# A change to a kernel

A Trainium2 kernel in raw Bass. Each change is traced through the code before it is run; then its result is given, and at the end why.

## The inputs

From the reference program:

~~~python
kernel_name = 'mk_macaron_d1_jaxref_r8_41a1f5'
~~~

The reference program's inputs, by name, type and shape:

~~~text
L0_attn_hidden_states: float32 [2, 512, 256]
L0_attn_Wq: float32 [256, 2048]
L0_attn_Wk: float32 [256, 2048]
L0_attn_Wv: float32 [256, 2048]
L0_attn_conv_q: float32 [4, 1, 2048]
L0_attn_conv_k: float32 [4, 1, 2048]
L0_attn_conv_v: float32 [4, 1, 2048]
L0_attn_Wb: float32 [256, 16]
L0_attn_Wfa: float32 [256, 128]
L0_attn_Wfb: float32 [128, 2048]
L0_attn_Wga: float32 [256, 128]
L0_attn_Wgb: float32 [128, 2048]
L0_attn_A_log: float32 [1, 1, 16, 1]
L0_attn_dt_bias: float32 [2048]
L0_attn_rms_scale: float32 [128]
L0_attn_Wo: float32 [2048, 256]
L0_ffn_W_base: float32 [256, 256]
L0_ffn_b_base: float32 [256]
L0_ffn_A_s: float32 [256, 16]
L0_ffn_B_s: float32 [16, 256]
L0_ffn_A_r: float32 [6, 256, 16]
L0_ffn_B_r: float32 [6, 16, 256]
L0_ffn_W_router: float32 [256, 6]
L0_ffn_b_router: float32 [6]
~~~

## The kernel

This version passes the check below. Parts that the changes do not touch are left out, as marked.

~~~python
from contextlib import ExitStack
import numpy as np
import concourse.bass as bass
from concourse import mybir
ALU = mybir.AluOpType
ACT = mybir.ActivationFunctionType
F32 = mybir.dt.float32
U8 = mybir.dt.uint8
AX = mybir.AxisListType
ds = bass.ds
P = 128
B, S, HID = 2, 512, 256
H, D = 16, 128
TAPS = 4
E, R, TOP = 6, 16, 2
T = B * S
C = 64
QUARTER = P // 4
NCH = S // C
KT = HID // P
G = 4
NG = H // G
UN = G * P
HU = UN // 2
LEVELS = [1 << l for l in range(C.bit_length() - 1)]
NL = len(LEVELS)
LN_EXP = "natural_log_exp_and_others"
SILU_TANH = "silu_and_others"
EPS_L2, EPS_RMS, EPS_LN = 1e-6, 1e-5, 1e-5
SCALE = float(D) ** -0.5
SOFT_MAX = 40.0
RW = (1 + E) * R
NROW = RW + 1
DT = 3 * TAPS
ITEMS = G * B
HALF = NCH // 2
UC = G * C
HC = UC // 2
TT0, NMAT0, AQ0 = 0, 1, NL + 1
L_BANK = (7, 3, 0, 0, 6, 1)
Y_BANK = (None, 3, 4, 1, 5, 4)
TM_BANK = (None, 0, 3, 4, 5)
TT_BANK = (None, None, None, None, None, 2)
T0_BANK, DG_BANK, KT_BANK, VR_BANK, U_BANK, O_BANK, OT_BANK, WO_BANK = 0, 2, 6, 7, 3, 0, 4, 6
Q_BANK, K_BANK, NN_BANK, V_BANK, F_BANK, GT_BANK = 1, 5, 6, 7, 2, 4
FRONT_BANKS = (0, 3, 4)
TURN_BANKS = ((0, 2), (1, 3)), ((0, 2), FRONT_BANKS[0:2]), ((1, 2), (0, 4))
LOW_BANKS = (4, 5), (3, 5)
HW_BANKS = (6, 7), (7, 6)
S_BANK = 6
NCK = NG * NCH
PW = S // 2
def build(nc, a, out):
    ctx = ExitStack()
    with ctx:
        def sb(name, shape):
            return ctx.enter_context(nc.sbuf_tensor(name, shape, F32))
        def sems(names):
            return [ctx.enter_context(nc.semaphore(x)) for x in names.split()]
        psum = ctx.enter_context(nc.psum_tensor("psum", [P, 8, 512], F32))
# ... lines 61 to 64 left out
        masks = ctx.enter_context(nc.sbuf_tensor("masks", [P, NL, HU], U8))
# ... lines 66 to 74 left out
        pad = sb("pad", [P, 3, B, TAPS - 1 + PW])
# ... lines 76 to 122 left out
        beta_rows = nc.dram_tensor("beta_rows", (NG * NCH, UN), F32, kind="Internal").ap()
# ... lines 124 to 141 left out
        low_done, low_copied, beta_done, beta_exp, beta_ready, beta_turned, beta_copied = sems("low_done low_copied beta_done beta_exp beta_ready beta_turned beta_copied")
# ... lines 143 to 149 left out
        conv0_done, conv1_done, conv2_done, conv3_done, dec_ready, decayed1 = sems(
            "conv0_done conv1_done conv2_done conv3_done dec_ready decayed1")
        decayed2, decayed3, decayed5, diag_done, diag_ready, f_done = sems(
            "decayed2 decayed3 decayed5 diag_done diag_ready f_done")
        gate_done, history_in, history_out, k_done, k_norm_ready, k_normed = sems(
            "gate_done history_in history_out k_done k_norm_ready k_normed")
        k_squared, kb_ready, kept0, kept1, kept2, kept4 = sems(
            "k_squared kb_ready kept0 kept1 kept2 kept4")
        kept5, kq_ready, kraw_ready, kst_done, kst_ready, level0_done = sems(
            "kept5 kq_ready kraw_ready kst_done kst_ready level0_done")
        level1_done, level2_done, level3_done, level4_done, level5_done, natural1_done = sems(
            "level1_done level2_done level3_done level4_done level5_done natural1_done")
        natural1_ready, natural2_done, natural2_ready, natural3_done, natural3_ready, natural4_done = sems(
            "natural1_ready natural2_done natural2_ready natural3_done natural3_ready natural4_done")
        natural4_ready, norm_done, norm_ln, o_done, og_ready, on_ready = sems(
            "natural4_ready norm_done norm_ln o_done og_ready on_ready")
        os_done, osq_ready, ot_done, ot_ready, q_done, q_norm_ready = sems(
            "os_done osq_ready ot_done ot_ready q_done q_norm_ready")
        q_normed, qraw_ready, r_done, rms_ready, s_done, sdec_ready = sems(
            "q_normed qraw_ready r_done rms_ready s_done sdec_ready")
        sp_ready, state_ready, summed2, summed3, summed4, summed5 = sems(
            "sp_ready state_ready summed2 summed3 summed4 summed5")
        t0_done, t0_ready, totals1_ready, totals2_ready, turned1_done, turned1_ready = sems(
            "t0_done t0_ready totals1_ready totals2_ready turned1_done turned1_ready")
        turned2_done, turned2_ready, turned3_done, turned3_ready, turned4_done, turned4_ready = sems(
            "turned2_done turned2_ready turned3_done turned3_ready turned4_done turned4_ready")
        turned5_done, turned5_ready, turned_cleared, u_done, us_ready, v_conv2_done = sems(
            "turned5_done turned5_ready turned_cleared u_done us_ready v_conv2_done")
        v_conv3_done, v_copied, v_done, v_tapped, vs_ready, wo_done = sems(
            "v_conv3_done v_copied v_done v_tapped vs_ready wo_done")
        x_added, y1_done, y2_done, y3_done, y4_done, y5_done = sems(
            "x_added y1_done y2_done y3_done y4_done y5_done")
        z_clipped, z_exp, z_ln = sems(
            "z_clipped z_exp z_ln")
        block = ctx.enter_context(nc.Block())
        def tiles_of(i):
            return slice(i * HALF, (i + 1) * HALF)
        def normed(f, k):
            if f == 2 and k == 0:
                return early_hn
            return hn[:, tiles_of(k)]
        def by_batch(ap):
            return [ap[b].rearrange("(c i) d -> i c d", i=C) for b in range(B)]
        def chunk(buf, c):
            return buf[:, :, :, ds(c * C, C)]
        def gbi(ap):
            return ap.rearrange("p (g b i) -> p g b i", g=G, b=B)
        def gbi2(ap):
            return ap.rearrange("p a (m i) -> p a m i", i=C)
        def half_low(ap, h):
            return ap[:, :, h * PW:(h + 1) * PW]
        def two(ap):
            return ap.rearrange("p (b s) -> p b s", b=B)
        def head_of(i):
            return i // (2 * G) * G + i % G
        def half_of(ap, i):
            h = i // G % 2
            return ap[:, :, h * PW:(h + 1) * PW]
        def piece(t, i):
            return half_of(qkv[:, t, i % G], i)
        def tap_weight(t, tap, i):
            return chan[:, t * TAPS + tap, head_of(i):head_of(i) + 1]
        def totals(l):
            return (tots[l].rearrange("p (n t) -> p n t", t=2)[:, :, i] for i in range(2))
        def first_pairs(ap):
            pairs_of = ap.rearrange("p g b (n t) -> p (g b) n t", t=2)
            return (pairs_of[:, :, :, i] for i in range(2))
        def spread_pair(ap):
            return ap.rearrange("p (a g) b i -> p a (g b) i", a=1).broadcast_to((P, 2, G * B, C))
        def gd(ap):
            return ap.rearrange("p (g d) -> p g d", g=G)
        def half(ap, h, upper):
            if len(ap.shape) == 3:
                return ap.rearrange("p a (n t) -> p a n t", t=2 * h)[:, :, :, upper * h:upper * h + h]
            return ap.rearrange("p (n t) -> p n t", t=2 * h)[:, :, upper * h:upper * h + h]
        def blocks(ap, h):
            return ap.rearrange("p (n t) -> p n t", t=h)
        def unit(ap, u):
            return ap[:, u * P:(u + 1) * P]
        def rows(b):
            return slice(b * C, (b + 1) * C)
        def cell(ap, b, u):
            return ap[b * C:(b + 1) * C, u * C:(u + 1) * C]
        def quarter(b, j):
            return slice(b * C + j * QUARTER, b * C + (j + 1) * QUARTER)
        def block_of(ap, b, u, j):
            return ap[quarter(b, j), u * C + j * QUARTER:u * C + (j + 1) * QUARTER]
        def tokens(b, u):
            return slice(u * P + b * C, u * P + (b + 1) * C)
        def pair(first, second):
            return pairs[:, first:second + 1:second - first]
        def spread(ap, n):
            return ap.rearrange("p (m o) -> p m o", o=1).broadcast_to((ap.shape[0], ap.shape[1], n))
        N_FFN = 8 + KT - 1
        N_SMALL = 6
        N_LOW = 3
        @block.sync
        def _(eng):
# ... lines 248 to 251 left out
            for dst, src in (
# ... lines 253 to 260 left out
                    (w_base[:, :, :], a["W_base"].rearrange("(k p) r -> p k r", p=P))):
                eng.dma_start(dst, src).then_inc(in_ffn, 16)
            TH = TAPS * H
            for dst, src in (
# ... lines 265 to 269 left out
                    (negA[:, :], a["A_log"].rearrange("a b h c -> (a b c) h").broadcast_to((P, H)))):
                eng.dma_start(dst, src).then_inc(in_small, 16)
            for dst, src in ((wfa, a["Wfa"]), (wga, a["Wga"]), (wbeta, a["Wb"])):
                eng.dma_start(dst, src.rearrange("(k p) r -> p k r", p=P)).then_inc(in_low, 16)
            def head_weights(g, hh):
                cols = ds((g * G + hh) * D, D)
                for i, w in enumerate(("Wq", "Wk", "Wv")):
                    eng.dma_start(gw[:, i, :, hh * D:(hh + 1) * D],
                                  a[w].rearrange("(k p) r -> p k r", p=P)[:, :, cols]).then_inc(in_w[hh], 16)
                eng.dma_start(gfb[:, hh * D:(hh + 1) * D], a["Wfb"][:, cols]).then_inc(in_w[hh], 16)
            def gate_weights(g):
                eng.dma_start(ggb[:, g % 2], a["Wgb"][:, ds(g * G * D, G * D)]).then_inc(in_gate[g % 2], 16)
            def output_weights(g):
                eng.dma_start(gwo[:, g % 2],
                              a["Wo"].rearrange("(h p) n -> p h n", p=P)[:, ds(g * G, G), :]).then_inc(in_wo[g % 2], 16)
# ... lines 285 to 294 left out
            for n in range(NCK):
# ... lines 296 to 302 left out
                if c == G and 1 <= g < NG - 1:
                    eng.wait_ge(gate_done, NCH * g)
                    gate_weights(g + 1)
                    eng.wait_ge(wo_done, NCH * g)
                    output_weights(g + 1)
            for i in range(2):
# ... lines 309 to 313 left out
        def move_hT(f, kt, i):
            src = bank[TURN_BANKS[f][i][kt]]
            if f == 1:
                return (hT[:, kt].rearrange("p (b c i) -> p c b i", b=B, c=NCH)[:, tiles_of(i)],
                        src[:, :].rearrange("p (c b i) -> p c b i", b=B, c=HALF))
            return hT[:, kt, i * 512:(i + 1) * 512], src[:, :]
        def base_of(j, c):
            return bank[TURN_BANKS[2 * j][c // HALF][c % HALF // 2]][:, (c % 2) * HID:(c % 2 + 1) * HID]
        @block.gpsimd
        def _(eng):
# ... lines 324 to 337 left out
            for b in range(B):
# ... lines 339 to 341 left out
                eng.wait_ge(pool_chain, 3 + b)
            def level_mask(l, base, step, mult):
                h = LEVELS[l]
                v = fmasks[:, l, :].rearrange("p (n t) -> p n t", t=h)
                return eng.affine_select(out=v, in_=v, compare_op=ALU.is_ge, fill=0.0, base=base,
                                         pattern=[[step, P // (2 * h)], [0, h]], channel_multiplier=mult)
# ... lines 348 to 372 left out
            def after(sem, count):
                if count > 0:
                    eng.wait_ge(sem, min(count, NCK))
            def block_totals(p, l, first=None):
                if l:
                    lower, upper = totals(l)
                    return eng.tensor_tensor(tots[l + 1], lower, upper, ALU.mult)
                lower, upper = first_pairs(first)
                return eng.tensor_tensor(tots[1].rearrange("p (m n) -> p m n", m=G * B), lower, upper, ALU.mult)
            def clear_turned(p):
                for b in range(B):
                    last = eng.memset(tt[quarter(b, 1), p, :].rearrange("p (u i) -> p u i", i=C)[:, :, 0:QUARTER], 0.0)
                return last
            def history_in_of(i):
                if i // G % 2:
                    return eng.tensor_copy(pad[:, :, :, 0:TAPS - 1], hist[:, i % G])
                return eng.memset(pad[:, :, :, 0:TAPS - 1], 0.0)
            def slot(t):
                p, q = t % 2, 1 - t % 2
                im4 = t + 4
                nm1 = t + 1
                n0 = t
                n2 = t - 2
                if 0 <= n2 < NCK:
                    after(totals2_ready, n2 + 2)
                    after(rms_ready, n2 + 0)
                    after(history_in, n2 + 6)
                    after(history_out, n2 + 6)
                    after(totals1_ready, n2 + 3)
                    after(turned4_ready, n2 + 1)
                    clear_turned(p).then_inc(turned_cleared, 1)
                if 0 <= n0 < NCK:
                    after(turned_cleared, n0 - 1)
                    after(decayed2, n0)
                    after(totals1_ready, n0 + 1)
                    block_totals(p, 1).then_inc(totals2_ready, 1)
                if 0 <= n2 < NCK:
                    after(turned_cleared, n2 + 1)
                    after(osq_ready, n2 + 1)
                    eng.tensor_tensor(ssq[:, 1], ssq[:, 0], eps_sum[:, :], ALU.add).then_inc(rms_chain, 1)
                    eng.wait_ge(rms_chain, n2 + 1)
                    eng.tensor_tensor(ssq[:, 2], ssq[:, 1], mhalf[:, :], ALU.pow).then_inc(rms_ready, 1)
                if 0 <= im4 < NCK:
                    after(turned_cleared, im4 - 5)
                    if im4 <= 5:
                        after(v_conv3_done, im4)
                    history_in_of(im4).then_inc(history_in, 1)
                    after(turned_cleared, im4 - 5)
                    after(history_in, im4 + 1)
                    if im4 <= 5:
                        after(k_normed, im4 + 1)
                    if im4 <= 5:
                        after(v_copied, im4 + 1)
                    eng.tensor_copy(hist[:, im4 % G], pad[:, :, :, PW:]).then_inc(history_out, 1)
                if 0 <= nm1 < NCK:
                    after(turned_cleared, nm1 - 2)
                    if nm1 >= 29:
                        after(decayed1, nm1)
                    after(dec_ready, nm1 + 4)
                    block_totals(q, 0, chunk(dec, nm1 % NCH)).then_inc(totals1_ready, 1)
            def early_inverse():
                eng.wait_ge(turned_cleared, NCK - 2)
                eng.wait_ge(early_squared, 1)
                eng.tensor_tensor(st[:, 3, tiles_of(0)], st[:, 2, tiles_of(0)], eps_ln[:, :], ALU.add).then_inc(pool_chain, 1)
                eng.wait_ge(pool_chain, 10)
                eng.tensor_tensor(st[:, 4, tiles_of(0)], st[:, 3, tiles_of(0)], mhalf[:, 0:HALF], ALU.pow).then_inc(ln_rstd, 1)
# ... lines 439 to 445 left out
        def _(eng):
            chain = [0]
            def link(ins):
                chain[0] += 1
                ins.then_inc(act_chain, 1)
                eng.wait_ge(act_chain, chain[0])
            def ln_scales(f, k):
                i = tiles_of(k)
                eng.wait_ge(ln_centred, 2 * f + k + 1)
                for c in range(k * HALF, (k + 1) * HALF):
                    last = eng.activation(junk[:, c], hn[:, c], ACT.Square, accum_out=st[:, 2, c:c + 1])
                link(last)
                link(eng.activation(st[:, 3, i], st[:, 2, i], ACT.Ln, bias=eps[:, 1:2], scale=1.0 / HID))
                eng.activation(st[:, 4, i], st[:, 3, i], ACT.Exp, scale=-0.5).then_inc(ln_rstd, 1)
            def ln_move(f, i):
                eng.wait_ge(ln_tr, 4 * f + 2 * i + 1)
                eng.activation(*move_hT(f, 0, i), ACT.Copy).then_inc(hT_act, 1)
            def ffn_exponent(j, i):
                eng.wait_ge(f_sub, 2 * j + i + 1)
                eng.activation(gt[:, tiles_of(i), :], lg[:, tiles_of(i), :], ACT.Exp).then_inc(f_exp, 1)
            def ffn_move(j, i):
                eng.wait_ge(f_hwT, 2 * j + i + 1)
                eng.activation(hwT[:, tiles_of(i), :].rearrange("p c t -> p (c t)"),
                               bank[HW_BANKS[j][i]][0:NROW, :], ACT.Copy).then_inc(f_hwTs, 1)
            eng.preload_act_table_set(LN_EXP)
            eng.wait_ge(ident_ready, 1)
# ... lines 472 to 485 left out
            def decay_low(h):
                eng.wait_ge(low_done, 1 + 2 * h)
                eng.activation(half_low(two(faT[:, :]), h), two(bank[FRONT_BANKS[2]]), ACT.Copy).then_inc(low_copied, 1)
            def gate_low(h):
                eng.wait_ge(low_done, 2 + 2 * h)
                eng.activation(gaT[:, tiles_of(h), :, :], bank[FRONT_BANKS[h]][:, :].rearrange("p (b c i) -> p c b i", b=B, i=C),
                               ACT.Copy).then_inc(low_copied, 1)
            def beta_exponent():
                eng.wait_ge(beta_done, 1)
                eng.activation(btok[:, :, :].rearrange("p c h -> p (c h)"), bank[FRONT_BANKS[2]][:, 0:NCH * H], ACT.Exp,
                               scale=-1.0).then_inc(beta_exp, 1)
            def beta_copies():
                for i in range(2):
                    eng.wait_ge(beta_turned, i + 1)
                    eng.activation(beta16[:, i * HALF * P:(i + 1) * HALF * P], bank[FRONT_BANKS[i]][0:H, :], ACT.Copy,
                                   scale=-1.0).then_inc(beta_copied, 1)
            def after(sem, count):
                if count > 0:
                    eng.wait_ge(sem, min(count, NCK))
            loaded = [LN_EXP]
            def table(name):
                if loaded[0] != name:
                    eng.preload_act_table_set(name)
                    loaded[0] = name
            def copy_natural(l):
                h = LEVELS[l]
                return eng.activation(half(tmat, h, 0), blocks(bank[TM_BANK[l]][:, 0:HC], h), ACT.Copy)
            def copy_turned(p, l):
                h = LEVELS[l]
                return eng.activation(half(tt[:, p], h, 1), blocks(bank[TT_BANK[l]][:, 0:HC], h), ACT.Copy)
            def inverse_norm(t):
                for h in range(2):
                    last = eng.activation(rr[rows(h), t], rl[rows(t)], ACT.Exp, scale=-0.5)
                return last
            def decay_state(p, n):
                for b in range(B):
                    for u in range(G if (n + 1) % NCH else 1):
                        last = eng.activation(unit(sdec[:, b], u), unit(state[:, b], u), ACT.Copy,
                                              scale=gamma[:, p, u * B + b:u * B + b + 1])
                return last
            def square_output():
                for u in range(G):
                    last = eng.activation(unit(osq, u), unit(bank[O_BANK], u), ACT.Square, accum_out=ssq[:, 0, u:u + 1])
                return last
            def scale_output():
                for u in range(G):
                    last = eng.activation(unit(og, u), unit(og, u), ACT.Copy, scale=ssq[:, 2, u:u + 1])
                return last
            def slot(t):
                p, q = t % 2, 1 - t % 2
                im5 = t + 5
                im4 = t + 4
                nm1 = t + 1
# ... lines 539 to 541 left out
                if 0 <= n0 < NCK:
                    eng.activation(tt[:, p], id64[:, :], ACT.Copy)
                if 0 <= im4 < NCK:
                    after(vs_ready, im4 - 4)
                    eng.activation(piece(2, im4), two(bank[V_BANK]), ACT.Copy, scale=tap_weight(2, TAPS - 1, im4)).then_inc(v_tapped, 1)
                if 0 <= n1 < NCK:
                    after(natural3_done, n1 + 1)
                    copy_natural(3).then_inc(natural3_ready, 1)
                if 0 <= n2 < NCK:
                    if n2 >= 31:
                        after(o_done, n2 + 1)
                    square_output().then_inc(osq_ready, 1)
                    if n2 == NCK - 1:
                        ln_move(2, 0)
                    decay_state(p, n2).then_inc(sdec_ready, 1)
                if 0 <= n2 < NCK:
                    after(og_ready, n2 + 1)
                    after(rms_ready, n2 + 1)
                    scale_output().then_inc(on_ready, 1)
                if 0 <= n1 < NCK:
                    after(natural4_done, n1 + 1)
                    copy_natural(4).then_inc(natural4_ready, 1)
                if 0 <= im4 < NCK:
                    if im4 == 0:
                        ln_move(1, 1)
                        decay_low(0)
                    if im4 == 1:
                        gate_low(0)
                        decay_low(1)
                    if im4 == 2:
                        gate_low(1)
                        beta_exponent()
                    if im4 == 3:
                        beta_copies()
                    if im4 == 0:
                        eng.wait_ge(clip_ready, 1)
                    if im4 <= 4:
                        after(f_done, im4 + 1)
                    eng.activation(zc, bank[F_BANK][:, :], ACT.Relu, bias=clip[:, head_of(im4):head_of(im4) + 1], scale=-1.0).then_inc(z_clipped, 1)
                    table(LN_EXP)
                    after(z_clipped, im4 + 1)
                    eng.activation(zc, zc, ACT.Exp, bias=soft_max[:, :], scale=-1.0).then_inc(z_exp, 1)
                if 0 <= n0 < NCK:
                    if n0 <= 0:
                        after(t0_done, n0 + 1)
                    after(y5_done, n0)
                    after(turned4_ready, n0)
                    eng.activation(tmat, bank[T0_BANK][:, 0:UC], ACT.Copy).then_inc(t0_ready, 1)
                if 0 <= im4 < NCK:
                    table(LN_EXP)
                    after(z_exp, im4 + 1)
                    eng.activation(sp, zc, ACT.Ln, bias=1.0).then_inc(z_ln, 1)
                if 0 <= n2 < NCK:
                    after(ot_done, n2 + 1)
                    eng.activation(oT, bank[OT_BANK][:, :], ACT.Copy).then_inc(ot_ready, 1)
                if 0 <= im5 < NCK:
                    if im5 <= 4:
# ... lines 599 to 603 left out
                if 0 <= n1 < NCK:
                    after(kst_done, n1 + 1)
                    eng.activation(kst, bank[KT_BANK][:, :], ACT.Copy).then_inc(kst_ready, 1)
                if 0 <= im4 < NCK:
                    table(LN_EXP)
                    after(sp_ready, im4 + 1)
                    eng.activation(half_of(dec[:, im4 % G], im4), two(sp), ACT.Exp, scale=negA[:, head_of(im4):head_of(im4) + 1]).then_inc(dec_ready, 1)
                if 0 <= n1 < NCK:
                    after(r_done, n1 + 1)
# ... lines 613 to 628 left out
                if 0 <= n1 < NCK:
                    after(u_done, n1 + 1)
                    eng.activation(us, bank[U_BANK][:, :], ACT.Copy).then_inc(us_ready, 1)
                if 0 <= im5 < NCK:
                    table(LN_EXP)
# ... lines 634 to 638 left out
                if 0 <= n0 < NCK:
                    table(SILU_TANH)
                    after(gate_done, n0 + 1)
                    eng.wait_ge(beta_stored, 16 * NG)
                    eng.activation(gate[:, n0 % 2], bank[GT_BANK][:, :], ACT.Tanh, scale=0.5)
                    after(natural2_done, n0 + 1)
                    copy_natural(2).then_inc(natural2_ready, 1)
                if 0 <= im5 < NCK:
                    after(v_conv3_done, im5)
                    if im5 <= 4:
                        after(v_done, im5 + 1)
                    eng.activation(pad[:, 2, :, TAPS - 1:], two(bank[V_BANK]), ACT.Copy).then_inc(v_copied, 1)
                if 0 <= nm1 < NCK:
                    table(SILU_TANH)
                    eng.activation(gbi(kraw[:, 1]), chunk(qkv[:, 0], nm1 % NCH), ACT.Silu).then_inc(qraw_ready, 1)
                if 0 <= n0 < NCK:
                    table(SILU_TANH)
                    eng.activation(gbi(vs), chunk(qkv[:, 2], n0 % NCH), ACT.Silu).then_inc(vs_ready, 1)
            eng.wait_ge(pool_free, 1)
            for t in range(-5, NCK - 1):
                slot(t)
            eng.wait_ge(ln_centred, 5)
            for c in range(HALF):
                last = eng.activation(early_junk[:, c], early_hn[:, c], ACT.Square, scale=float(HID) ** -0.5,
                                      accum_out=st[:, 2, c:c + 1])
            last.then_inc(early_squared, 1)
            for t in range(NCK - 1, NCK + 1):
                slot(t)
            table(LN_EXP)
            slot(NCK + 1)
            ffn_exponent(1, 0)
            ffn_move(1, 0)
            ln_scales(2, 1)
            ln_move(2, 1)
            ffn_exponent(1, 1)
            ffn_move(1, 1)
        @block.tensor
        def _(eng):
            def keep_busy(count, to):
                for _ in range(count):
                    eng.matmul(bank[to][:, 0:UC], ones[:, :], id64[:, :], start=True, stop=True)
            def ln_turn(f, i):
                eng.wait_ge(ln_ready, 2 * f + i + 1)
                for kt in range(KT):
                    for c in range(HALF):
                        last = eng.transpose(bank[TURN_BANKS[f][i][kt]][:, c * P:(c + 1) * P],
                                             normed(f, i)[:, c, kt * P:(kt + 1) * P], ident[:, :])
                    last.then_inc(ln_tr, 1)
            def ln_turned(f, i):
                eng.wait_ge(hT_act, 2 * f + i + 1)
                eng.wait_ge(hT_dve, 2 * f + i + 1)
            def ffn_low(j, i):
                for c in range(i * HALF, (i + 1) * HALF):
                    for kt in range(KT):
                        last = eng.matmul(bank[LOW_BANKS[j][i]][:, (c % HALF) * P:(c % HALF) * P + RW + E],
                                          hT[:, kt, c * P:(c + 1) * P], w_a[:, kt, :], start=(kt == 0), stop=(kt == KT - 1))
                last.then_inc(f_low, 1)
            def ffn_base(j, i):
                for c in range(i * HALF, (i + 1) * HALF):
                    for kt in range(KT):
                        eng.matmul(base_of(j, c), hT[:, kt, c * P:(c + 1) * P],
                                   w_base[:, kt, :], start=(kt == 0 and c % 2 == 0), stop=False, skip_group_check=True)
            def ffn_turn(j, i):
                eng.wait_ge(f_hw, 2 * j + i + 1)
                for c in range(i * HALF, (i + 1) * HALF):
                    last = eng.transpose(bank[HW_BANKS[j][i]][0:NROW, (c % HALF) * P:(c % HALF + 1) * P],
                                         hw[:, c, :], ident[:, :])
                last.then_inc(f_hwT, 1)
            def ffn_experts(j, i):
                eng.wait_ge(f_hwTs, 2 * j + i + 1)
                for c in range(i * HALF, (i + 1) * HALF):
                    last = eng.matmul(base_of(j, c), hwT[:, c, :], w_b[:, :], start=False, stop=True, skip_group_check=True)
                    if c % 2:
                        last.then_inc(f_out, 1)
# ... lines 713 to 734 left out
            def low_rank(w, h, to):
                for kt in range(KT):
                    last = eng.matmul(two(bank[FRONT_BANKS[to]]), w[:, kt, :], half_low(two(hT[:, kt]), h),
                                      start=(kt == 0), stop=(kt == KT - 1))
                last.then_inc(low_done, 1)
            def beta_columns():
                for b in range(B):
                    for c in range(NCH):
                        for kt in range(KT):
                            last = eng.matmul(bank[FRONT_BANKS[2]][b * C:(b + 1) * C, c * H:(c + 1) * H],
                                              hT[:, kt, b * S + c * C:b * S + (c + 1) * C],
                                              wbeta[:, kt, :], start=(kt == 0), stop=(kt == KT - 1))
                last.then_inc(beta_done, 1)
            def beta_turn():
                eng.wait_ge(beta_ready, 1)
                for c in range(NCH):
                    last = eng.transpose(bank[FRONT_BANKS[c // HALF]][0:H, (c % HALF) * P:(c % HALF + 1) * P], btok[:, c, :], ident[:, :])
                    if c % HALF == HALF - 1:
                        last.then_inc(beta_turned, 1)
            def after(sem, count):
                if count > 0:
                    eng.wait_ge(sem, min(count, NCK))
            def columns(i, t, to):
                hh, h = i % G, i // G % 2
                for kt in range(KT):
                    last = eng.matmul(two(bank[to]), gw[:, t, kt, hh * D:(hh + 1) * D],
                                      two(hT[:, kt])[:, :, h * PW:(h + 1) * PW], start=(kt == 0), stop=(kt == KT - 1))
                return last
            def decay_columns(i):
                hh, h = i % G, i // G % 2
                return eng.matmul(two(bank[F_BANK]), gfb[:, hh * D:(hh + 1) * D],
                                  two(faT[:, :])[:, :, h * PW:(h + 1) * PW], start=True, stop=True)
            def gate_product(n):
                return eng.matmul(bank[GT_BANK][:, :], gaT[:, n % NCH].rearrange("p b i -> p (b i)"), ggb[:, n // NCH % 2],
                                  start=True, stop=True)
            def channel_sums():
                for t in range(2):
                    last = eng.matmul(bank[NN_BANK][rows(t), :], ones[:, 0:C], sq[:, t], start=True, stop=True)
                return last
# ... lines 774 to 791 left out
            def diagonal(p):
                for u in range(G):
                    for b in range(B):
                        last = eng.matmul(cell(bank[DG_BANK][:, 0:UC], b, u), ks[:, p, tokens(b, u)],
                                          kraw[:, 1, tokens(b, u)], start=True, stop=True)
                return last
            def first_natural(p):
                for u in range(G):
                    for b in range(B):
                        for j in range(2):
                            last = eng.matmul(block_of(bank[T0_BANK][:, 0:UC], b, u, j), block_of(tt[:, p], b, u, j),
                                              block_of(id64, b, 0, j), start=True, stop=True)
                return last
            def block_products(o, l, left, right, upper):
                h = LEVELS[l]
                per = QUARTER // (2 * h)
                for u in range(G):
                    for b in range(B):
                        for j in range(2):
                            last = eng.matmul(o[quarter(b, j), u, j * per:(j + 1) * per], block_of(left, b, u, j),
                                              half(block_of(right, b, u, j), h, upper), start=True, stop=True)
                return last
            def inverse_y(l):
                h = LEVELS[l]
                o = bank[Y_BANK[l]][:, 0:HC].rearrange("p (u n t) -> p u n t", u=G, t=h)
                if l < NL - 1:
                    return block_products(o, l, nmat[:, l], tmat, 0)
                for u in range(G):
                    for b in range(B):
                        last = eng.matmul(o[rows(b), u], cell(nmat[:, l], b, u)[0:QUARTER], half(cell(tmat, b, u), h, 0)[0:QUARTER],
                                          start=True, stop=True)
                return last
            def inverse_natural(p, l):
                h = LEVELS[l]
                o = bank[TM_BANK[l]][:, 0:HC].rearrange("p (u n t) -> p u n t", u=G, t=h)
                return block_products(o, l, tt[:, p], fmat[:, l - 1], 0)
            def inverse_turned(p, l):
                h = LEVELS[l]
                o = bank[TT_BANK[l]][:, 0:HC].rearrange("p (u n t) -> p u n t", u=G, t=h)
                for u in range(G):
                    for b in range(B):
                        last = eng.matmul(o[rows(b), u], cell(fmat[:, l - 1], b, u)[QUARTER:C],
                                          half(cell(tt[:, p], b, u), h, 1)[QUARTER:C], start=True, stop=True)
                return last
            def cells(every):
                both = [(u, b) for u in range(G) for b in range(B)]
                return both if every else both[-1:]
            def keys_state(p, n):
                for u, b in cells(n % NCH):
                    last = eng.matmul(unit(bank[VR_BANK], u)[rows(b), :], kq[:, p, 0, tokens(b, u)], unit(state[:, b], u),
                                      start=False, stop=True, skip_group_check=True)
                return last
            def queries_state(p, n):
                for u in range(G if n % NCH else 1):
                    for b in range(B):
                        last = eng.matmul(unit(bank[O_BANK], u)[rows(b), :], kq[:, p, 1, tokens(b, u)], unit(state[:, b], u),
                                          start=(u == 0), stop=False, skip_group_check=True)
                return last
            def solve(p):
                for u in range(G):
                    for b in range(B):
                        last = eng.matmul(unit(bank[U_BANK], u)[rows(b), :], cell(tt[:, p], b, u), unit(rs, u)[rows(b), :],
                                          start=True, stop=True)
                return last
            def queries_new(p):
                for u in range(G):
                    for b in range(B):
                        last = eng.matmul(unit(bank[O_BANK], u)[rows(b), :], cell(aq[:, p], b, u), unit(us, u)[rows(b), :],
                                          start=False, stop=True, skip_group_check=True)
                return last
            def new_state(n):
                for u, b in cells((n + 1) % NCH):
                    last = eng.matmul(unit(bank[S_BANK + b], u), unit(kst, u)[rows(b), :], unit(us, u)[rows(b), :],
                                      start=True, stop=True)
                return last
            def turn_keys(p):
                for u in range(G):
                    last = eng.transpose(unit(bank[KT_BANK], u), unit(ks[:, p], u), ident[:, :])
                return last
            def turn_values():
                for u in range(G):
                    last = eng.matmul(unit(bank[VR_BANK], u), unit(vs, u), ident[:, :], start=(u == 0), stop=False,
                                      is_transpose=True, skip_group_check=True)
                return last
            def turn_output():
                for u in range(G):
                    last = eng.transpose(unit(bank[OT_BANK], u), unit(og, u), ident[:, :])
                return last
            def project_output(n):
                for u in range(G):
                    last = eng.matmul(bank[WO_BANK][:, 0:HID], unit(oT, u), gwo[:, n // NCH % 2, u, :],
                                      start=(u == 0), stop=(u == G - 1))
                return last
            def slot(t):
# ... lines 886 to 891 left out
                if 0 <= im4 < NCK:
                    after(v_tapped, im4)
                    columns(im4, 2, V_BANK).then_inc(v_done, 1)
                if 0 <= n1 < NCK:
                    after(us_ready, n1)
# ... lines 897 to 1025 left out
                if 0 <= n2 < NCK:
# ... lines 1027 to 1029 left out
                    if n2 >= 31:
                        after(ot_ready, n2 + 1)
                    project_output(n2).then_inc(wo_done, 1)
                if 0 <= n0 < NCK:
                    eng.wait_ge(in_gate[n0 // NCH % 2], 16 * (n0 // (2 * NCH)) + 16)
# ... lines 1035 to 1052 left out
        def _(eng):
            chain = [0]
            def link(ins):
                chain[0] += 1
                ins.then_inc(dve_chain, 1)
                eng.wait_ge(dve_chain, chain[0])
            def ln_centre(f, k):
                i = tiles_of(k)
                link(eng.tensor_reduce(st[:, 0, i], x[:, i, :], AX.X, ALU.add))
                link(eng.tensor_scalar(st[:, 1, i], st[:, 0, i], 1.0 / HID, None, ALU.mult))
                eng.tensor_tensor(normed(f, k), x[:, i, :], spread(st[:, 1, i], HID), ALU.subtract).then_inc(ln_centred, 1)
            def ln_scale(f, k):
                i = tiles_of(k)
                eng.wait_ge(ln_rstd, 2 * f + k + 1)
                eng.tensor_tensor(normed(f, k), normed(f, k), spread(st[:, 4, i], HID), ALU.mult).then_inc(ln_ready, 1)
            def ln_move(f, i):
                eng.wait_ge(ln_tr, 4 * f + 2 * i + 2)
                eng.tensor_copy(*move_hT(f, 1, i)).then_inc(hT_dve, 1)
            def low_of(j, i):
                return bank[LOW_BANKS[j][i]][:, :].rearrange("p (c r) -> p c r", c=HALF)
            def ffn_logits(j, i):
                s = tiles_of(i)
                eng.wait_ge(f_low, 2 * j + i + 1)
                link(eng.tensor_tensor(lg[:, s, :], low_of(j, i)[:, :, RW:RW + E],
                                       brow[:, :].rearrange("p (o e) -> p o e", o=1).broadcast_to((P, HALF, E)), ALU.add))
                link(eng.tensor_reduce(sm[:, 0, s], lg[:, s, :], AX.X, ALU.max))
                eng.tensor_tensor(lg[:, s, :], lg[:, s, :], spread(sm[:, 0, s], E), ALU.subtract).then_inc(f_sub, 1)
            def ffn_gates(j, i):
# ... lines 1081 to 1097 left out
                eng.tensor_tensor(
                    hw[:, s, R:RW].rearrange("p c (e r) -> p c e r", e=E),
                    low_of(j, i)[:, :, R:RW].rearrange("p c (e r) -> p c e r", e=E),
                    gt[:, s, :].rearrange("p c (e o) -> p c e o", o=1).broadcast_to((P, HALF, E, R)), ALU.mult).then_inc(f_hw, 1)
            def ffn_add(j, k):
                for i in range(2 * k, 2 * k + 2):
                    eng.wait_ge(f_out, NCH // 2 * j + i + 1)
                    v = x[:, 2 * i:2 * i + 2, :].rearrange("p c d -> p (c d)")
                    last = eng.scalar_tensor_tensor(out=v, in0=bank[TURN_BANKS[2 * j][k][i % 2]][:, :], scalar=0.5, in1=v,
                                                    op0=ALU.mult, op1=ALU.add)
                last.then_inc(x_ready, 1)
                eng.wait_ge(x_ready, 2 * j + k + 1)
            def output_scale(g):
                eng.wait_ge(in_wo[g % 2], 16 * (g // 2) + 16)
                eng.tensor_scalar(gwo[:, g % 2], gwo[:, g % 2], rmsc[:, :], -0.5 * float(D) ** 0.5, ALU.mult, ALU.mult).then_inc(wos_ready, 1)
            eng.memset(psum[:, :, 0:UC], 0.0)
            for k in range(2):
# ... lines 1115 to 1126 left out
            eng.wait_ge(chan_ready, 1)
            eng.tensor_scalar(clip[:, :], chan[:, DT, :], -1.0, SOFT_MAX, ALU.mult, ALU.add).then_inc(clip_ready, 1)
            eng.wait_ge(in_ffn, 16 * N_FFN)
            eng.wait_ge(pool_free, 1)
            ffn_logits(0, 0)
            ffn_gates(0, 0)
            ffn_logits(0, 1)
            ffn_gates(0, 1)
            for k in range(2):
                ffn_add(0, k)
                ln_centre(1, k)
            ln_scale(1, 0)
            ln_move(1, 0)
            ln_scale(1, 1)
            def beta_inverse():
                eng.wait_ge(beta_exp, 1)
                link(eng.tensor_scalar(btok[:, :, :], btok[:, :, :], 1.0, None, ALU.add))
                eng.reciprocal(btok[:, :, :], btok[:, :, :]).then_inc(beta_ready, 1)
            def after(sem, count):
                if count > 0:
                    eng.wait_ge(sem, min(count, NCK))
            def conv(tap, i):
                for t in range(2):
                    src = pad[:, t, :, tap:tap + PW]
                    if tap == 0:
                        last = eng.tensor_scalar(piece(t, i), src, tap_weight(t, 0, i), None, ALU.mult)
                    else:
                        last = eng.scalar_tensor_tensor(out=piece(t, i), in0=src, scalar=tap_weight(t, tap, i),
                                                        in1=piece(t, i), op0=ALU.mult, op1=ALU.add)
                return last
            def conv_v(tap, i):
                return eng.scalar_tensor_tensor(out=piece(2, i), in0=pad[:, 2, :, tap:tap + PW], scalar=tap_weight(2, tap, i),
                                                in1=piece(2, i), op0=ALU.mult, op1=ALU.add)
            def inverse_sum(l):
                h = LEVELS[l]
                lower = [half(v, h, 0) for v in (fmat[:, l - 1], id64[:, :])]
                return eng.tensor_tensor(lower[0], lower[1], blocks(bank[Y_BANK[l]][:, 0:HC], h), ALU.add)
            def turn_inverse(p):
                return eng.transpose(tt[:, p], tmat)
            def update_state(n):
                if n % NCH == NCH - 1:
                    return eng.memset(state[:, :, :], 0.0)
                return eng.tensor_tensor(state[:, :, :], sdec[:, :, :], psum[:, S_BANK:S_BANK + 2], ALU.add)
            def add_output(n):
                return eng.tensor_tensor(x[:, n % NCH, :], x[:, n % NCH, :], bank[WO_BANK][:, 0:HID], ALU.add)
            def decays(p, l, first=None):
                h = LEVELS[l]
                if l:
# ... lines 1175 to 1189 left out
            def keep_pairs(p, l):
                h = LEVELS[l]
                o = pair(NMAT0 + l if l else TT0 + p, AQ0 + p)
                mask = masks[:, l].rearrange("p (a n t) -> p a n t", a=2, t=h)
                return eng.copy_predicated(half(o, h, 1), mask,
                                           bank[L_BANK[l]][:, 0:UC].rearrange("p (a n t) -> p a n t", a=2, t=h))
            def slot(t):
# ... lines 1197 to 1203 left out
                if 0 <= im4 < NCK:
                    after(conv0_done, im4 + 1)
                    conv(1, im4).then_inc(conv1_done, 1)
                    if im4 == 0:
                        ln_move(1, 1)
                    if im4 == 2:
                        beta_inverse()
                    after(z_ln, im4 + 1)
                    eng.scalar_tensor_tensor(out=sp, in0=bank[F_BANK][:, :], scalar=chan[:, DT, head_of(im4):head_of(im4) + 1], in1=sp, op0=ALU.add, op1=ALU.max).then_inc(sp_ready, 1)
                if 0 <= n0 < NCK:
                    after(y1_done, n0 + 1)
                    inverse_sum(1)
                    after(level2_done, n0 + 1)
                    keep_pairs(p, 2).then_inc(kept2, 1)
                    decays(p, 2).then_inc(decayed2, 1)
                if 0 <= im4 < NCK:
                    after(conv1_done, im4 + 1)
                    conv(2, im4).then_inc(conv2_done, 1)
                    conv_v(1, im4).then_inc(v_conv2_done, 1)
                if 0 <= n0 < NCK:
                    after(level3_done, n0 + 1)
                    keep_pairs(p, 3)
                    after(y2_done, n0 + 1)
                    inverse_sum(2).then_inc(summed2, 1)
                    after(natural1_ready, n0 + 1)
                    turn_inverse(p).then_inc(turned1_ready, 1)
                    decays(p, 3).then_inc(decayed3, 1)
                if 0 <= im4 < NCK:
                    after(conv2_done, im4 + 1)
                    conv(3, im4).then_inc(conv3_done, 1)
                if 0 <= n2 < NCK:
                    if n2 < NCK - 1:
                        after(wo_done, n2 + 1)
                        add_output(n2).then_inc(x_added, 1)
                if 0 <= im5 < NCK:
                    after(conv3_done, im5)
                    after(q_norm_ready, im5 + 1)
                    if im5 <= 6:
                        after(history_out, im5)
                    eng.tensor_tensor(pad[:, 0, :, TAPS - 1:], two(bank[Q_BANK]), two(rr[:, 0]), ALU.mult).then_inc(q_normed, 1)
                if 0 <= im4 < NCK:
                    if im4 >= 31:
                        after(v_conv2_done, im4 + 1)
                    conv_v(2, im4).then_inc(v_conv3_done, 1)
                if 0 <= im5 < NCK:
                    after(k_norm_ready, im5 + 1)
                    eng.tensor_tensor(pad[:, 1, :, TAPS - 1:], two(bank[K_BANK]), two(rr[:, 1]), ALU.mult).then_inc(k_normed, 1)
                if 0 <= nm1 < NCK:
                    after(kraw_ready, nm1 + 1)
                    eng.wait_ge(in_beta[q], 16 * (nm1 // 2) + 16)
                    eng.tensor_tensor(ks[:, q], kraw[:, 0], bb[:, q], ALU.mult).then_inc(kb_ready, 1)
                if 0 <= n0 < NCK:
                    after(level4_done, n0 + 1)
# ... lines 1257 to 1262 left out
                if 0 <= nm1 < NCK:
                    after(os_done, nm1 - 1)
                    after(qraw_ready, nm1 + 1)
                    eng.tensor_tensor(gbi2(kq[:, q]), gbi2(kraw[:, :, :]), spread_pair(chunk(dec, nm1 % NCH)), ALU.mult).then_inc(kq_ready, 1)
                    after(diag_done, nm1 + 1)
                    eng.tensor_tensor(aq[:, q], id64[:, :], bank[DG_BANK][:, 0:UC], ALU.mult).then_inc(diag_ready, 1)
                if 0 <= n0 < NCK:
                    after(kept4, n0 + 1)
# ... lines 1271 to 1273 left out
                    after(level0_done, nm1 + 1)
                    decays(q, 0, chunk(dec, nm1 % NCH))
                if 0 <= n1 < NCK:
                    after(osq_ready, n1 + 1)
                    eng.scalar_tensor_tensor(out=og, in0=gate[:, n1 % 2], scalar=1.0, in1=bank[O_BANK][:, :], op0=ALU.add, op1=ALU.mult).then_inc(og_ready, 1)
                if 0 <= nm1 < NCK:
                    after(diag_ready, nm1 + 1)
                    keep_pairs(q, 0).then_inc(kept0, 1)
                if 0 <= n0 < NCK:
                    after(y4_done, n0 + 1)
                    after(natural3_ready, n0 + 1)
                    turn_inverse(p).then_inc(turned3_ready, 1)
                    inverse_sum(4).then_inc(summed4, 1)
                    decays(p, 5).then_inc(decayed5, 1)
                if 0 <= im5 < NCK:
                    after(history_in, im5 + 1)
                    if im5 <= 3:
                        after(v_tapped, im5 + 1)
                    conv_v(0, im5)
                    if im5 <= 3:
                        after(k_normed, im5 + 1)
                    conv(0, im5).then_inc(conv0_done, 1)
                if 0 <= n1 < NCK:
                    if n1 < NCK - 1:
                        after(s_done, n1 + 1)
                        after(sdec_ready, n1 + 1)
                        update_state(n1).then_inc(state_ready, 1)
                if 0 <= n0 < NCK:
                    after(y5_done, n0 + 1)
                    inverse_sum(5).then_inc(summed5, 1)
                if 0 <= nm1 < NCK:
                    after(level1_done, nm1 + 1)
                    keep_pairs(q, 1).then_inc(kept1, 1)
                    decays(q, 1).then_inc(decayed1, 1)
                if 0 <= n0 < NCK:
                    after(natural4_ready, n0 + 1)
                    turn_inverse(p).then_inc(turned4_ready, 1)
                if t % NCH == NCH // 2 and t < NCK - NCH:
                    output_scale(t // NCH + 1)
            for t in range(-5, NCK - 2):
# ... lines 1314 to 1323 left out
            ffn_gates(1, 0)
            eng.wait_ge(wo_done, NCK)
            add_output(NCK - 1).then_inc(x_added, 1)
            eng.wait_ge(x_added, NCK)
# ... lines 1328 to 1334 left out
_PRE = {"L0_attn_hidden_states": "x"}
_INS = ["L0_attn_hidden_states", "L0_attn_Wq", "L0_attn_Wk", "L0_attn_Wv", "L0_attn_conv_q", "L0_attn_conv_k",
# ... lines 1337 to 1339 left out
def kernel(**inputs):
# ... lines 1341 to 1346 left out
    for name in _INS:
# ... lines 1348 to 1350 left out
        aps[short] = nc.dram_tensor(f"in_{name}", v.shape, _mybir.dt.from_np(v.dtype), kind="ExternalInput").ap()
    out = nc.dram_tensor("out", (B, S, HID), F32, kind="ExternalOutput").ap()
# ... lines 1353 to 1356 left out
~~~

## The check

Each version is built for the chip and then run in the instruction-level simulator with its race detector on. The run must end, and the outputs must be finite and agree with the reference within bounds. A version can fail by a data race, a semaphore race, a deadlock, NaN or inf, wrong values, a read of memory that it has not written, or a refusal by the build. The simulator fills memory that was never written with NaN and refuses most reads of bytes that still belong to an earlier tile. The race detector takes semaphore waits and drains, with what follows from them, as order. Queue order serves between TensorE's matmuls and transposes, except in the row-tile case below; on another engine it does not order a compute instruction's write after an earlier compute instruction's read, whatever the distance. It also counts as data races, when nothing orders them, two engines on one PSUM bank and 32-partition quadrant, reads included; two matmuls from different row tiles of one tiling mode into one bank and quadrant; and two Pool instructions in which different Q7 cores both read or both write the same 16 partitions, the cores being counted from each operand's start partition. A wait on an engine's compute instruction covers its earlier compute instructions. Most reads of SBUF or PSUM bytes last written under another tensor's name are refused, padding included.

## Change 1, to the kernel above

~~~diff
--- before.py
+++ after.py
@@ -175,8 +175,8 @@
             "turned2_done turned2_ready turned3_done turned3_ready turned4_done turned4_ready")
         turned5_done, turned5_ready, turned_cleared, u_done, us_ready, v_conv2_done = sems(
             "turned5_done turned5_ready turned_cleared u_done us_ready v_conv2_done")
-        v_conv3_done, v_copied, v_done, v_tapped, vs_ready, wo_done = sems(
-            "v_conv3_done v_copied v_done v_tapped vs_ready wo_done")
+        v_conv1_done, v_conv3_done, v_copied, v_done, v_tapped, vs_ready, wo_done = sems(
+            "v_conv1_done v_conv3_done v_copied v_done v_tapped vs_ready wo_done")
         x_added, y1_done, y2_done, y3_done, y4_done, y5_done = sems(
             "x_added y1_done y2_done y3_done y4_done y5_done")
         z_clipped, z_exp, z_ln = sems(
@@ -517,6 +517,10 @@
                 for h in range(2):
                     last = eng.activation(rr[rows(h), t], rl[rows(t)], ACT.Exp, scale=-0.5)
                 return last
+            def first_taps(i):
+                for t in range(2):
+                    last = eng.activation(piece(t, i), pad[:, t, :, 0:PW], ACT.Copy, scale=tap_weight(t, 0, i))
+                return last
             def decay_state(p, n):
                 for b in range(B):
                     for u in range(G if (n + 1) % NCH else 1):
@@ -562,6 +566,12 @@
                     after(natural4_done, n1 + 1)
                     copy_natural(4).then_inc(natural4_ready, 1)
                 if 0 <= im4 < NCK:
+                    if im4 == 3:
+                        eng.wait_ge(beta_done, 1)
+                    after(k_normed, im4 + 1)
+                    after(history_in, im4 + 1)
+                    after(vs_ready, im4 - 4)
+                    first_taps(im4).then_inc(conv0_done, 1)
                     if im4 == 0:
                         ln_move(1, 1)
                         decay_low(0)
@@ -1147,12 +1157,8 @@
                     eng.wait_ge(sem, min(count, NCK))
             def conv(tap, i):
                 for t in range(2):
-                    src = pad[:, t, :, tap:tap + PW]
-                    if tap == 0:
-                        last = eng.tensor_scalar(piece(t, i), src, tap_weight(t, 0, i), None, ALU.mult)
-                    else:
-                        last = eng.scalar_tensor_tensor(out=piece(t, i), in0=src, scalar=tap_weight(t, tap, i),
-                                                        in1=piece(t, i), op0=ALU.mult, op1=ALU.add)
+                    last = eng.scalar_tensor_tensor(out=piece(t, i), in0=pad[:, t, :, tap:tap + PW],
+                                                    scalar=tap_weight(t, tap, i), in1=piece(t, i), op0=ALU.mult, op1=ALU.add)
                 return last
             def conv_v(tap, i):
                 return eng.scalar_tensor_tensor(out=piece(2, i), in0=pad[:, 2, :, tap:tap + PW], scalar=tap_weight(2, tap, i),
@@ -1219,6 +1225,7 @@
                 if 0 <= im4 < NCK:
                     after(conv1_done, im4 + 1)
                     conv(2, im4).then_inc(conv2_done, 1)
+                    after(v_conv1_done, im4 + 1)
                     conv_v(1, im4).then_inc(v_conv2_done, 1)
                 if 0 <= n0 < NCK:
                     after(level3_done, n0 + 1)
@@ -1289,10 +1296,7 @@
                     after(history_in, im5 + 1)
                     if im5 <= 3:
                         after(v_tapped, im5 + 1)
-                    conv_v(0, im5)
-                    if im5 <= 3:
-                        after(k_normed, im5 + 1)
-                    conv(0, im5).then_inc(conv0_done, 1)
+                    conv_v(0, im5).then_inc(v_conv1_done, 1)
                 if 0 <= n1 < NCK:
                     if n1 < NCK - 1:
                         after(s_done, n1 + 1)
~~~

### Trace

1. Hunks in order.
   - Semaphore list: adds `v_conv1_done`.
   - ScalarE helper `first_taps(i)`: writes `piece(0, i)` and `piece(1, i)` in `qkv`, and reads `pad[:, 0:2, :, 0:256]` and `chan`.
   - ScalarE slot: for item t+4, waits on `k_normed`, `history_in` and `vs_ready` (plus `beta_done` when im4 is 3), runs `first_taps`, and increments `conv0_done`.
   - VectorE `conv`: the tap 0 branch goes.
   - VectorE slot: a wait on `v_conv1_done` before `conv_v(1, im4)`.
   - VectorE tail: `conv(0, im5)` and its `k_normed` wait go; `conv_v(0, im5)` increments `v_conv1_done`.

2. Operands. `first_taps` is an `ACT.Copy` with a [P,1] scale `tap_weight(t, 0, i)`, an SBUF input of [128, 2, 256] and an SBUF output of the same shape. The neighbouring V tap already uses a Copy with such a scale. The Trainium skill ("ScalarE: Activation LUTs") states out = func(scale * in + bias) with pointer scales, and says copy is in every table set. No table change is needed and no PSUM bank is touched. NCK = 4*8 = 32.

3. Are the pad bytes ready for `first_taps`? VectorE writes `pad[:, 0, :, 3:]` (`q_normed`), then `pad[:, 1, :, 3:]` (`k_normed`). `after(k_normed, im4 + 1)` covers both, since a wait on an engine's compute instruction covers its earlier compute instructions. Pool writes columns 0 to 2, and `after(history_in, im4 + 1)` covers them. For item 0 at t=-4 both counts are 1. For item 10 at t=6 both are 11. For item 31 at t=27 both are 32. Every input byte is ordered.

4. Does ScalarE overwrite `qkv` while something still reads it? Item i = 8g+4h+j replaces half h of head j, last needed by chunk n = 8(g-1)+4h+3 = 8g+4h-5. The printed Q silu reads that chunk at t = n-1, and V at t = n.
   - For j=0 the write is in slot t = i-4 = n+1, and `after(vs_ready, im4 - 4)` asks for n+1, which is that slot-n silu.
   - Example: item 8 (t=4) replaces half 0 of head 0, last used by chunk 3. `vs_ready` >= 4 is the V silu of item 3 in slot 3, and the Q and K silus precede it on ScalarE.
   
   The same-engine write after read is therefore ordered by a semaphore, not by queue order. Earlier VectorE writes of that piece ended before `k_normed` of the new item.

5. Does tap 1 see tap 0? `after(conv0_done, im4 + 1)` stands before `conv(1, im4)`. All 32 increments now come from ScalarE in order, so count i+1 means item i. Among the printed lines only VectorE waits on this semaphore, and since only ScalarE increments it, no mixed increments arise.

6. Is the new pad read finished before pad is rewritten? VectorE's next `q_normed` follows `after(conv3_done, im5)`, and conv 3 of the prior item sits behind its `conv0_done` wait, so those columns are safe. Pool's head columns need a second look.
   - For im4 <= 5, `after(v_conv3_done, im4)` covers the previous item's VectorE taps, which lie beyond its `conv0_done` wait.
   - For im4 = 6 (Pool slot 2), slot 1 ended with `after(dec_ready, nm1 + 4)`, that is 6. ScalarE's `dec` of item 5 follows `first_taps(5)` on its queue.
   - For im4 = 31 (slot 27), slot 26 waited for `dec_ready` 31, the count of item 30.
   
   Each head write is behind the preceding `first_taps`.

7. What did VectorE lose? `conv0_done` used to prove VectorE's own work to the end of the previous slot; now it proves only as far as that item's `k_normed`. Lost between them are, among others, `kb_ready`, `kq_ready`, `aq`, `og` and `conv_v(0)`. The candidates after the wait include these:
   - `conv(1)` uses pieces and pad, both proved in steps 3 and 5.
   - The `sp` update waits on `z_ln`.
   - `inverse_sum(1)` waits on `y1_done`. `keep_pairs(p, 2)` updates `aq[:, p]` behind `level2_done`; `level_products` and the TensorE waits are left out, so that dependence cannot be read directly.
   
   Slots 28 and 29 have im4 = 32 and 33, so they have no `conv0_done` wait at all in the version that passed, yet they still run those steps on n0. The only printed extra ordering there is on Pool (`nm1 >= 29`). The matrix chain therefore has its own order among VectorE instructions.

8. The V chain has its own order too: `conv_v(1)` does read what `conv_v(0)` wrote, but it stands behind `after(conv1_done, im4 + 1)`, raised by VectorE's own `conv(1, im4)`, which comes after that `conv_v(0)`. `after(v_conv1_done, im4 + 1)` is met by `conv_v(0, im5)` of the previous slot: item 0 is written at t=-5 and read at t=-4 with count 1, item 31 at t=26 and t=27 with count 32. The link holds with or without this wait. `conv_v(0)` keeps its `history_in` and `v_tapped` waits; the removed `k_normed` wait stood after it.

9. Can ScalarE stall for ever at the new place? In slot t it needs `k_normed` t+5, issued in VectorE slot t-1. The norm values for that item come from ScalarE slot t-1 (its im5 = t+4), and `z_ln` of item t+3 from that slot too. VectorE's tail in slot t-1 waits for `natural4_ready` and `osq_ready` from ScalarE slot t, but both are issued before `first_taps` there and after VectorE's `k_normed`. Pool slot t needs `osq_ready` t-1 before `history_in`; that square is also earlier in ScalarE's slot. Pool's `dec_ready` in slot t follows `history_in`. No cycle appears.

10. Startup, where `first_taps` precedes `ln_move(1, 1)` and the low copies.
    - t=-4: `k_normed` 1 comes from VectorE slot -5, before its own `ln_move(1, 1)`. Item 0 uses half 0 of `hT`, filled by move 0. `history_in` 1 was already needed by `conv_v(0, 0)` before VectorE's `ln_move(1, 1)`, so Pool does not hang on that turn.
    - t=-3: `k_normed` 2 follows `z_ln` 1, from ScalarE slot -4.
    - t=-2: `k_normed` 3 comes from VectorE slot -3, with no beta work in between.
    - t=-1: `k_normed` 4 follows `beta_inverse`, whose `beta_exp` came from ScalarE slot -2. `beta_done` was already awaited in `beta_exponent` in slot -2, so the extra wait cannot block.

11. Could early pieces share storage with startup buffers? The allocations are left out. The old VectorE write came after its `k_normed`, `history_in` and `v_tapped` of the item. The new write has the first two as waits and stands behind ScalarE's own tap instruction, one slot later. VectorE's earlier evidence, `beta_exp` included, travels through `k_normed`. Nothing printed is lost.

12. Values. Tap 0 is still `pad * weight` in fp32 over the same window, and taps 1 to 3 are unchanged. One more semaphore is used; the total is not visible.

13. Weighing. No fault was found. The riskiest new access is ScalarE's write of `piece(0/1, im4)` over old Q/K data, closed by `after(vs_ready, im4 - 4)`; next is VectorE's lost self-order, where the V chain is covered by `after(conv1_done, im4 + 1)` and again by `after(v_conv1_done, im4 + 1)`. What remains is in the lines left out. The forecast is a pass.

Verdict before the run: it passes the check (chance of passing: 86 in 100).

### Result

The version passed the check. It also gave the right result on a Trainium2 chip.

## Why change 1 passed

A near version deadlocked:

~~~text
DeadlockException: Deadlock detected!
simulate(): machine quiescent with 47 timeline(s) still parked — deadlock:
  core 0 I-115: parked on SemWait { wait: SyncWait { sync_type: semaphore, id: 160, ant_name: Some("f_done"), wait_mode: sem_ge_imm, wait_value: Some(7), wait_reg: None }, receive_overhead_ns: 0 }
  core 0 I-1402: parked on SemWait { wait: SyncWait { sync_type: semaphore, id: 162, ant_name: Some("history_in"), wait_mode: sem_ge_imm, wait_value: Some(7), wait_reg: None }, receive_overhead_ns: 4 }
[cut]
~~~

From that version to this one:

~~~diff
--- before.py
+++ after.py
@@ -567,4 +567,10 @@
                     copy_natural(4).then_inc(natural4_ready, 1)
                 if 0 <= im4 < NCK:
+                    if im4 == 3:
+                        eng.wait_ge(beta_done, 1)
+                    after(k_normed, im4 + 1)
+                    after(history_in, im4 + 1)
+                    after(vs_ready, im4 - 4)
+                    first_taps(im4).then_inc(conv0_done, 1)
                     if im4 == 0:
                         ln_move(1, 1)
@@ -659,11 +665,4 @@
                     table(SILU_TANH)
                     eng.activation(gbi(vs), chunk(qkv[:, 2], n0 % NCH), ACT.Silu).then_inc(vs_ready, 1)
-                if 0 <= im5 < NCK:
-                    if im5 == 3:
-                        eng.wait_ge(beta_done, 1)
-                    after(k_normed, im5 + 1)
-                    after(history_in, im5 + 1)
-                    after(vs_ready, im5 - 4)
-                    first_taps(im5).then_inc(conv0_done, 1)
             eng.wait_ge(pool_free, 1)
             for t in range(-5, NCK - 1):
~~~

The easiest thing to break was the position of `first_taps` on the in-order ScalarE queue. Its item 6 waits with `after(history_in, im4 + 1)`, count 7. Pool raises that count in slot 2, but only after `after(osq_ready, n2 + 1)`, count 1. ScalarE gives that increment in its own slot 2, with `square_output().then_inc(osq_ready, 1)`.

Here the call uses im4, so item 6 falls in slot 2, behind `square_output` and the `rms_ready` wait. Pool can go on to `history_in_of(im4)` and the wait is met.

The near version called `first_taps(im5)` at the end of slot 1. ScalarE then waited for `history_in` 7 before reaching slot 2, while Pool waited for `osq_ready` 1 before it could raise `history_in` to 7. The message shows a park on `history_in` with `wait_value: Some(7)`, very likely this wait. The park on `f_done` 7 is likely downstream.

The rule comes from the code: a wait must not stand ahead of the same queue's increment on which it depends.

The trace in hindsight. Step 9 decided it: Pool needs `osq_ready` t-1 before `history_in`, and "that square is also earlier in ScalarE's slot".

Step 7 is false in "now it proves only as far as that item's `k_normed`". From slot 2 ScalarE also passes `after(og_ready, n2 + 1)`, count t-1, before `first_taps`. VectorE raises that count in slot t-1, so its `kb_ready`, `kq_ready`, `aq` and `og` work is still covered for items 6 to 31. Step 7 is also false in "to the end of the previous slot": the old `conv(0, im5)` stood before `update_state`, `inverse_sum(5)`, `keep_pairs(q, 1)`, `decays(q, 1)` and the turn 4 work of that slot, so `conv0_done` never proved those.

Step 7 left the matrix chain to lines left out, and step 11 rested on unprinted allocations. The pass settles both for the checker; the chip run shows a right result, not that every order is safe.

To carry over. When an instruction moves between engines and takes its waits along, follow each awaited increment back through the other engine's earlier waits. Confirm that none needs an increment standing later on the new queue, starting with the first slot in which those conditional waits become active.
